# Filler matmuls on the tensor engine through the setup and key/value phases, into spare PSUM columns

A Trainium2 kernel in raw Bass, reviewed for correctness before it was run.

## The reference

~~~python
import numpy as np
import jax
import jax.numpy as jnp
def _softmax(x, axis=-1):
    return jax.nn.softmax(x, axis=axis)
def _gelu(x):
    return jax.nn.gelu(x, approximate=True)
def _silu(x):
    return jax.nn.silu(x)
def _sigmoid(x):
    return jax.nn.sigmoid(x)
def _layernorm(x, axis=-1, eps=1e-05):
    m = jnp.mean(x, axis=axis, keepdims=True)
    v = jnp.var(x, axis=axis, keepdims=True)
    return (x - m) / jnp.sqrt(v + eps)
def _scatter_add(tgt, idx, src, axis=0):
    return tgt.at[idx].add(src)
def _segment_sum(src, seg, n):
    return jax.ops.segment_sum(src, seg, n)
kernel_name = 'mk_gps_d1_gnn_r8_34b063'
def setup_inputs(seed: int=0):
    np.random.seed(seed)
    _w = jnp.asarray
    def _rec_inputs():
        import jax
        import jax.numpy as jnp
        _gk = jax.random.key(seed)
        x = -0.0002117 + 1 * jax.random.normal(jax.random.fold_in(_gk, 1), (6250, 256), jnp.float32)
        _s = jax.random.randint(jax.random.fold_in(_gk, 2), (100000,), 0, 6250, jnp.int32)
        _d = jax.random.randint(jax.random.fold_in(_gk, 3), (100000,), 0, 6250, jnp.int32)
        _loop = jnp.arange(6250, dtype=jnp.int32)
        src = jnp.concatenate([_s, _d, _loop])
        dst = jnp.concatenate([_d, _s, _loop])
        _o = jnp.argsort(dst, stable=True)
        src = src[_o]
        dst = dst[_o]
        return (x, src, dst)
    x, src, dst = _rec_inputs()
    def _L0_gnn_setup():
        import jax, jax.numpy as jnp
        import numpy as np
        N_NODES = 12500
        N_EDGES = 400000
        IN_FEAT = 256
        OUT_FEAT = 256
        EPS = 1e-12
        key = jax.random.key(seed)
        k1, k2, k3, k4, k5 = jax.random.split(key, 5)
        x = jax.random.normal(k1, (N_NODES, IN_FEAT), dtype=jnp.float32)
        W = jax.random.normal(k2, (IN_FEAT, OUT_FEAT), dtype=jnp.float32) / np.sqrt(IN_FEAT)
        b = jax.random.normal(k3, (OUT_FEAT,), dtype=jnp.float32) * 0.01
        src = jax.random.randint(k4, (N_EDGES,), 0, N_NODES, dtype=jnp.int32)
        dst = jax.random.randint(k5, (N_EDGES,), 0, N_NODES, dtype=jnp.int32)
        return {'x': x, 'W': W, 'b': b, 'src': src, 'dst': dst}
    _L0_gnn_all = _L0_gnn_setup()
    _L0_gnn_in = {k: v for k, v in _L0_gnn_all.items() if k in ('W', 'b')}
    del _L0_gnn_all
    def _L0_mix_setup():
        import jax, jax.numpy as jnp
        import numpy as np
        HEADS, DIM_HEAD = (8, 64)
        EPS = 1e-05
        def instance_norm(t):
            mu = jnp.mean(t, axis=-1, keepdims=True)
            var = jnp.mean((t - mu) ** 2, axis=-1, keepdims=True)
            return (t - mu) * jax.lax.rsqrt(var + EPS)
        key = jax.random.key(seed)
        k1, k2, k3, k4 = jax.random.split(key, 4)
        B, N, D = (8, 1024, 256)
        inner = HEADS * DIM_HEAD
        x = jax.random.normal(k1, (B, N, D), jnp.float32)
        w_qkv = jax.random.normal(k2, (3 * inner, D), jnp.float32) / np.sqrt(D).astype(np.float32)
        w_out = jax.random.normal(k3, (D, inner), jnp.float32) / np.sqrt(inner).astype(np.float32)
        b_out = 0.01 * jax.random.normal(k4, (D,), jnp.float32)
        return {'x': x, 'w_qkv': w_qkv, 'w_out': w_out, 'b_out': b_out}
    _L0_mix_all = _L0_mix_setup()
    _L0_mix_in = {k: v for k, v in _L0_mix_all.items() if k in ('w_qkv', 'w_out', 'b_out')}
    del _L0_mix_all
    def _L0_ffn_setup():
        import math
        import jax, jax.numpy as jnp
        import numpy as np
        CAPACITY_FACTOR = 1.25
        key = jax.random.key(seed)
        ks = jax.random.split(key, 5)
        B, L, D, F, E = (8, 1024, 256, 1024, 8)
        h = jax.random.normal(ks[0], (B, L, D), dtype=jnp.float32)
        gate_w = jax.random.normal(ks[1], (D, E), dtype=jnp.float32) * 0.02
        gate_b = jnp.zeros((E,), dtype=jnp.float32)
        w1 = jax.random.normal(ks[2], (E, D, F), dtype=jnp.float32) * (1.0 / math.sqrt(D))
        b1 = jnp.zeros((E, F), dtype=jnp.float32)
        w2 = jax.random.normal(ks[3], (E, F, D), dtype=jnp.float32) * (1.0 / math.sqrt(F))
        b2 = jnp.zeros((E, D), dtype=jnp.float32)
        return {'h': h, 'gate_w': gate_w, 'gate_b': gate_b, 'w1': w1, 'b1': b1, 'w2': w2, 'b2': b2}
    _L0_ffn_all = _L0_ffn_setup()
    _L0_ffn_in = {k: v for k, v in _L0_ffn_all.items() if k in ('gate_w', 'gate_b', 'w1', 'b1', 'w2', 'b2')}
    del _L0_ffn_all
    return {'x': x, 'src': src, 'dst': dst, 'L0_gnn_W': _L0_gnn_in['W'], 'L0_gnn_b': _L0_gnn_in['b'], 'L0_mix_w_qkv': _L0_mix_in['w_qkv'], 'L0_mix_w_out': _L0_mix_in['w_out'], 'L0_mix_b_out': _L0_mix_in['b_out'], 'L0_ffn_gate_w': _L0_ffn_in['gate_w'], 'L0_ffn_gate_b': _L0_ffn_in['gate_b'], 'L0_ffn_w1': _L0_ffn_in['w1'], 'L0_ffn_b1': _L0_ffn_in['b1'], 'L0_ffn_w2': _L0_ffn_in['w2'], 'L0_ffn_b2': _L0_ffn_in['b2']}
def reference(x, src, dst, L0_gnn_W, L0_gnn_b, L0_mix_w_qkv, L0_mix_w_out, L0_mix_b_out, L0_ffn_gate_w, L0_ffn_gate_b, L0_ffn_w1, L0_ffn_b1, L0_ffn_w2, L0_ffn_b2):
    import jax
    import jax.numpy as jnp
    def _L0_gnn_ref(x, W, b, src, dst):
        import jax, jax.numpy as jnp
        import numpy as np
        N_NODES = 12500
        N_EDGES = 400000
        IN_FEAT = 256
        OUT_FEAT = 256
        EPS = 1e-12
        N = x.shape[0]
        ones = jnp.ones(src.shape[0], dtype=x.dtype)
        deg_out = jnp.maximum(jax.ops.segment_sum(ones, src, num_segments=N), 1.0)
        deg_in = jnp.maximum(jax.ops.segment_sum(ones, dst, num_segments=N), 1.0)
        h = x * jax.lax.rsqrt(deg_out)[:, None]
        agg = jax.ops.segment_sum(h[src], dst, num_segments=N)
        h = agg * jax.lax.rsqrt(deg_in)[:, None]
        h = h @ W + b
        h = jax.nn.relu(h)
        nrm = jnp.maximum(jnp.linalg.norm(h, axis=1, keepdims=True), EPS)
        return h / nrm
    def _L0_mix_ref(x, w_qkv, w_out, b_out):
        import jax, jax.numpy as jnp
        import numpy as np
        HEADS, DIM_HEAD = (8, 64)
        EPS = 1e-05
        def instance_norm(t):
            mu = jnp.mean(t, axis=-1, keepdims=True)
            var = jnp.mean((t - mu) ** 2, axis=-1, keepdims=True)
            return (t - mu) * jax.lax.rsqrt(var + EPS)
        B, N, _ = x.shape
        H, Dh = (HEADS, DIM_HEAD)
        qkv = jnp.einsum('bnd,ed->bne', x, w_qkv)
        q, k, v = jnp.split(qkv, 3, axis=-1)
        def to_heads(t):
            return t.reshape(B, N, H, Dh).transpose(0, 2, 1, 3)
        q, k, v = (to_heads(q), to_heads(k), to_heads(v))
        k = instance_norm(k)
        v = instance_norm(v)
        dots = jnp.einsum('bhnd,bhne->bhde', k, v)
        out = jnp.einsum('bhnd,bhde->bhne', q, dots) / N
        out = out.transpose(0, 2, 1, 3).reshape(B, N, H * Dh)
        return jnp.einsum('bne,de->bnd', out, w_out) + b_out
    def _L0_ffn_ref(h, gate_w, gate_b, w1, b1, w2, b2):
        import math
        import jax, jax.numpy as jnp
        import numpy as np
        CAPACITY_FACTOR = 1.25
        B, L, D = h.shape
        E = gate_w.shape[1]
        T = B * L
        C = max(1, math.ceil(CAPACITY_FACTOR * T / E))
        x = h.reshape(T, D)
        logits = x @ gate_w + gate_b
        probs = jax.nn.softmax(logits, axis=-1)
        idx = jnp.argmax(probs, axis=-1)
        prb = jnp.take_along_axis(probs, idx[:, None], axis=1)[:, 0]
        one_hot = jax.nn.one_hot(idx, E, dtype=jnp.float32)
        pos = (jnp.cumsum(one_hot, axis=0) * one_hot).sum(-1).astype(jnp.int32) - 1
        kept = pos < C
        pos_safe = jnp.where(kept, pos, C)
        buf = jnp.zeros((E, C, D), dtype=h.dtype).at[idx, pos_safe].set(x, mode='drop')
        hmid = jax.nn.relu(jnp.einsum('ecd,edf->ecf', buf, w1) + b1[:, None, :])
        ybuf = jnp.einsum('ecf,efd->ecd', hmid, w2) + b2[:, None, :]
        pos_g = jnp.minimum(pos, C - 1)
        y_tok = ybuf[idx, pos_g] * (prb * kept)[:, None]
        y = y_tok.reshape(B, L, D)
        y = jnp.nan_to_num(y, nan=0.0, posinf=10000.0, neginf=-10000.0)
        return y
    xn = _layernorm(x, axis=-1)
    x = x + _L0_gnn_ref(xn, L0_gnn_W, L0_gnn_b, src, dst) + _L0_mix_ref(xn[None], L0_mix_w_qkv, L0_mix_w_out, L0_mix_b_out)[0]
    x = x + _L0_ffn_ref(_layernorm(x, axis=-1)[None], L0_ffn_gate_w, L0_ffn_gate_b, L0_ffn_w1, L0_ffn_b1, L0_ffn_w2, L0_ffn_b2)[0]
    return x
_drawn_inputs = setup_inputs
def setup_inputs(seed=0):
    import zlib
    import numpy as np
    out = dict(_drawn_inputs(seed))
    spreads = {'L0_ffn_gate_b': (0.0, 0.1), 'L0_ffn_b1': (0.0, 0.691), 'L0_ffn_b2': (0.0, 0.488)}
    factors = {'L0_gnn_b': 8.0, 'L0_mix_b_out': 4.807}
    for name, (base, spread) in spreads.items():
        noise = np.random.default_rng([zlib.crc32(name.encode()), seed]).standard_normal(out[name].shape)
        drawn = base * np.exp(spread * noise) if base else spread * noise
        out[name] = jnp.asarray(drawn.astype(out[name].dtype))
    for name, factor in factors.items():
        out[name] = (out[name] * factor).astype(out[name].dtype)
    return out
~~~

## The kernel before

This version passed the check below.

Parts that the change does not touch are left out, as marked.

~~~python
import concourse.bass as bass
import numpy as np
from concourse import mybir
from collections import namedtuple
from contextlib import ExitStack
F32 = mybir.dt.float32
F32R = mybir.dt.float32r
F16 = mybir.dt.float16
BF16 = mybir.dt.bfloat16
I32 = mybir.dt.int32
ALU = mybir.AluOpType
ACT = mybir.ActivationFunctionType
AX = mybir.AxisListType
P = 128
N = 6250
D = 256
DC = D // P
E = 206250
NB = -(-N // P)
NPAD = NB * P
LAST = N - (NB - 1) * P
EP = -(-E // P)
TAIL = E - (P - 1) * EP
HT = 32
NBE = NB + NB % 2
LOW = 64
HIGH = NPAD // LOW
HS = -(-EP // HT)
NT = HS * HT
HBUF = 2
HFIRST = 4
HLEAD = 1
ROW = 125
NROW = E // ROW
SC = 15
SP_ = NROW // SC
assert ROW * NROW == E and SC * SP_ == NROW and EP >= TAIL > 0
SLOT = 64
TILES = P // 2
CHUNK = 16
CG = CHUNK // 4
CHUNKS = TILES // CHUNK
GROUP = 4
SLOTS = TILES // GROUP
RING = 4
XMAX = E // SLOT + 1
H = 8
DH = 64
INNER = H * DH
IC = INNER // P
NE = 8
FF = 1024
FC = FF // P
CAP = -(-5 * N // (4 * NE))
CT = -(-CAP // P)
CROWS = CT * P
CLAST = CAP - (CT - 1) * P
CEVEN = -(-CAP // 2) * 2
HSCALE = 2048.0
TOKW = 2 * D
NQ = NB // 2
EPS = 1e-5
KV_C = 22
H_LATE = {KV_C: (21, 22, 23, *range(24, 35)), KV_C + 1: (*range(35, 40), *range(9)), NQ: (9, 10, 11, *range(40, NB))}
H_POOL = range(12, 21)
N_LATE = sum(len(t) for t in H_LATE.values())
H_TILES = 3
N_TILES = N_LATE - len(H_LATE[NQ]) + H_TILES
HPLACES = (0, 2)
assert HFIRST + HBUF + HBUF * KV_C + HLEAD == HS and KV_C + 2 == NQ
assert sorted((*H_POOL, *(t for ts in H_LATE.values() for t in ts))) == [*range(NB)]
assert all(t < 2 * q + 2 for q, ts in H_LATE.items() for t in ts)
G_PAIR, G_FIRST = 5, 3
EB = 7
ROW_PAIR = 3
assert 0 < NB % ROW_PAIR and 2 + NB // ROW_PAIR < KV_C
assert NB % EB == 0
KSTEP = 256.0
MIX_STEPS = 6
FIN_STEPS = MIX_STEPS + 1
GROUP_STEPS = 17
ROUTES = ((0, 8), (8, 15), (15, 21), (21, 23))
assert all(a[1] == b[0] for a, b in zip(ROUTES, ROUTES[1:])) and ROUTES[-1][1] == NQ - 1
ROUTE_W = 2 * max(b - a for a, b in ROUTES)
TINY = 1e-30
DG = D + NE
GROUPS = ((0, CT // 2), (CT // 2, CT // 4), (CT // 2 + CT // 4, CT - CT // 2 - CT // 4))
UPS = len(GROUPS) * FC
Y_STEPS = 2
NY = 4
NH = 4
XB = 6
GATHERED = (7, 13, 19)
LONE = NB - 3
Unit = namedtuple("Unit", "at blocks")
UNITS = [Unit(q, (2 * q, 2 * q + 1)) for q in GATHERED] + [Unit(NQ - 2, (LONE,))]
SUMMED = [b for u in UNITS for b in u.blocks]
GB = len(SUMMED)
GB_AT = [2 * i for i in range(len(UNITS))]
GROUNDS = 35
OVER = 2
REST = SLOT - GROUNDS
OVER_SLOT = 6
OVER_FROM, OVER_V = 3, 2 * REST + 2
OVER_ROWS_AT, OVER_ROWS_LONE = 30, 10
OVER_MARKS, OVER_SUMS, OVER_COPY = 16, 8, 5
GACC = 2
GSPACE = 24
GATHER_AT, GATHER_STEP = 2.5, 0.15
SCATTER_EACH, SCATTER_GROUPS = 3, 2
HG = 7
H_GROUPS = (3, 4, 0, 2, 5, 6, 1)
DENSE = [b for b in range(NB) if b not in SUMMED]
AT_POS = {b: p for p, b in enumerate(DENSE)}
assert NB % HG == 0 and HG * D <= 2048 and GROUNDS <= SLOT
ROWS_LATE = {1: 2, 2: 3}
# ... lines 117 to 124 left out
def build(nc, x, src, dst, gnn_w, gnn_b, w_qkv, w_out, b_out, gate_w, gate_b, w1, b1, w2, b2, out):
    ctx = ExitStack()
    def sb(name, shape, dt=F32):
        return ctx.enter_context(nc.sbuf_tensor(name, shape, dt))
    def sem(name):
        return ctx.enter_context(nc.semaphore(name))
    def dram(name, shape, dt=F32):
        return nc.dram_tensor(name, shape, dt, kind="Internal").ap()
# ... lines 133 to 138 left out
    def room(stack, name, shape, dt=F32):
        return stack.enter_context(nc.sbuf_tensor(name, shape, dt, side="right"))
# ... lines 141 to 153 left out
    ATN = NB * P // 2
    AT = [reg_a[:, k * ATN:(k + 1) * ATN].bitcast(F16).rearrange("p (h d) -> p h d", h=NB) for k in range(2)]
    HIN, LON = CHUNK * 2 * NB // 2, CHUNK * P // 2
# ... lines 157 to 165 left out
    WN = DC * FF
# ... lines 167 to 169 left out
    GXN = CT * TOKW
# ... lines 171 to 259 left out
    ident = sb("ident", [P, P])
    ident16 = sb("ident16", [P, P], F16)
    utri = sb("utri", [P, P])
    utri16, ones16 = sb("utri16", [P, P], F16), sb("ones16", [P, P], F16)
    ones = sb("ones", [P, P], BF16)
    zeros16 = sb("zeros16", [1, 512], F16)
# ... lines 266 to 301 left out
    OG = GB * OVER
# ... lines 303 to 314 left out
    over_mask = over_room(2 * OVER * REST).rearrange("p (g j) -> p g j", j=REST)
    over_found = over_room(4 * OVER * REST).rearrange("p (g w j) -> p g w j", w=2, j=REST)
    o = 2048
    over_rows = [over_room(2 * OVER * D).rearrange("p (m c d) -> p m c d", m=2, c=OVER) for _ in range(2)]
    assert o <= 4096
    over_sb = [rows[:, :, 0, :] for rows in over_rows]
    norm_bc, gnn_b_bc = sb("norm_bc", [P, D]), sb("gnn_b_bc", [P, D])
    mix_bc, b_out_bc = sb("mix_bc", [P, DG]), sb("b_out_bc", [P, D])
    gate_w_sb = sb("gate_w_sb", [P, DC, NE])
    gate_b_bc = sb("gate_b_bc", [P, NE])
    b1_cols = sb("b1_cols", [P, NE * FC])
    b2_all = [sb(f"b2_all{k}", [P, D]) for k in range(2)]
    ln_junk = [b_[:, :] for b_ in b2_all]
    xn_t = sb("xn_t", [P, 2, D])
    xnT_t = sb("xnT_t", [P, 2, 2, D], F16)
    x_t = sb("x_t", [P, 2, D])
    turned = (xnT_t, mix_hl[:, :, :, :].rearrange("p l c d -> p (l c d)")[:, 0:4 * D].rearrange(
        "p (l m d) -> p l m d", l=2, m=2))
    less16 = sb("less16", [P, P], F16)
    hid_full += [b_[:, :, :].rearrange("p m d -> p (m d)") for b_ in (x_t, xn_t)]
    gw_hl = x_t[:, :, :].rearrange("p m d -> p (m d)").bitcast(F16).rearrange("p (l c d) -> p l c d", l=2, c=DC)
    hist_sb = sb("hist_sb", [2 * LOW, HIGH])
    routed = sb("routed", [P, NE], F16)
    slot_prb = sb("slot_prb", [P, NE * CT])
    tokens = sb("tokens", [1, NE], I32)
    inv_acc = sb("inv_acc", [P, 2 * NE * CT])
    inv_i = sb("inv_i", [P, NE * CT], I32)
    inv_f = sb("inv_f", [P, NE * CT])
    inv_m = sb("inv_m", [P, NE * CT])
    take_idx, give_idx = ([sb(f"{n}_idx{k}", [P, CT], I32) for k in range(2)] for n in ("take", "give"))
    names = iter(range(320))
    def small(n=1):
        a = next(names)
        for _ in range(n - 1):
            next(names)
        return tiny[:, a:a + n]
    kv_var, kv_sd, kv_rs, kv_sc = small(32), small(32), small(32), small(16)
    kv_max, kv_inv, kv_eps = small(16), small(16), small(16)
    f_ss, f_nr, f_nc, f_rn, f_sd2, f_rstd = (small(2) for _ in range(6))
    f_bn = [small(6) for _ in range(2)]
    f_mv = small(4).rearrange("p (m s) -> p m s", s=2)
    bank = [ctx.enter_context(nc.psum_tensor(f"bank{k}", [P, 512], F32)) for k in range(8)]
    kv_ps = (bank[1:3], bank[5:7])
    dots_ps = bank[3]
    kvT_ps = bank[4]
    hw_ps = bank[0][:, 0:D]
    hist_ps = bank[7][0:2 * LOW, 0:HIGH]
    deg_ps = bank[7][:, 128:128 + NB]
    head_ps, end_ps = bank[0][:, 0:NB], bank[7][:, 192:192 + NB]
    degT_ps, more_ps = bank[7][0:NB, 256:384], bank[7][0:1, 384:384 + NB]
    wkv_n2, gw_n2 = bank[1:3], bank[3][:, 0:D]
    wT_ps = (*bank[1:7], bank[4])
    agg_ps = bank[0:2]
    tile_ps = [bank[k] for k in (2, 5, 6, 3)]
    key_ps = bank[4][:, 0:2 * TILES].rearrange("p (w t) -> p w t", w=2)
    inv_ps = bank[4][:, 256:256 + 2 * NE * CT]
    tp_ps = bank[7][:, :].bitcast(F16).rearrange("p (l m d) -> p l m d", l=2, m=2)
    mix_ps = bank[7][:, :].rearrange("p (m d) -> p m d", m=2)
    r_ps, m_ps, mix_n2 = (bank[1], bank[7]), bank[7], bank[7][:, 0:DG]
    gate_ps = bank[7][:, 0:2 * NE].rearrange("p (m e) -> p m e", m=2)
    total_ps = bank[2][:, 3 * NE:4 * NE]
    over_at_ps = bank[4][:, 128:128 + 2 * OVER * OVER_V].rearrange("p (g v) -> p g v", v=OVER_V)
    over_cum_ps = bank[4][:, 128:128 + GB]
    assert 128 + 2 * OVER * OVER_V <= 384
    over_ps = bank[7][:, :].rearrange("p (m d) -> p m d", m=2)
    cum_ps = bank[4][:, 384:384 + ROUTE_W * NE].rearrange("p (b e) -> p b e", e=NE)
    pads_set, src_in, head_in, pad_src = sem("pads_set"), sem("src_in"), sem("head_in"), sem("pad_src")
    consts, x_in, w_in, pool_c = sem("consts"), [sem(f"x_in{g}") for g in range(4)], sem("w_in"), sem("pool_c")
    w_in2, wkv_in = sem("w_in2"), sem("wkv_in")
    head_set, head_cnt, row_set, rows_in = (
        sem("head_set"), sem("head_cnt"), sem("row_set"), sem("rows_in"))
    rows_ok, sums_set = sem("rows_ok"), sem("sums_set")
    edge_set, end_ready, degin_set, degT_ready, more_set, more_out = (
        sem(n) for n in ("edge_set", "end_ready", "degin_set", "degT_ready", "more_set", "more_out"))
    slots_in, key_int = sem("slots_in"), sem("key_int")
    hi_set, hist_out, deg_ready = sem("hi_set"), sem("hist_out"), sem("deg_ready")
    wT_ready, wT_out = sem("wT_ready"), sem("wT_out")
    hot_ready, hot_used, hist_done = sem("hot_ready"), sem("hot_used"), sem("hist_done")
    deg_rt, deg_ok = sem("deg_rt"), sem("deg_ok")
    deg_set = sem("deg_set")
    ln_act, ln_var, ln_rec, ln_bias, xn_set = (sem(n) for n in ("ln_act", "ln_var", "ln_rec", "ln_bias", "xn_set"))
    edge_pool = sem("edge_pool")
    h_hi, h_lo, h_pool = sem("h_hi"), sem("h_lo"), sem("h_pool")
    dve_pre, gw_in = sem("dve_pre"), sem("gw_in")
    xnT_set, hw_ready, hw_out = sem("xnT_set"), sem("hw_ready"), sem("hw_out")
    passed, base_set, kv_v = sem("passed"), sem("base_set"), sem("kv_v")
    key_set, key_ready, key_out, tiles_set, tile_ready, tile_out = (
        sem(n) for n in ("key_set", "key_ready", "key_out", "tiles_set", "tile_ready", "tile_out"))
    agg_done, agg_out = sem("agg_done"), sem("agg_out")
    h_stored, idx_set, acc_out = sem("h_stored"), sem("idx_set"), sem("acc_out")
    x_done = sem("x_done")
    either = [sem(f"round_or_gather{n}") for n in range(9)]
    x_pool, x_in_s, x_dve, x_key, x_keyT, x_keyT_out, x_tiles, x_tile, x_tile_out = either
# ... lines 408 to 414 left out
    OVER_SET = 2 + len(UNITS)
# ... lines 416 to 419 left out
    WKV = {n: i + 1 for i, n in enumerate((
        "sq_set", "n2_ready", "norm_set", "norm_rt"))}
    unit_set, unit_hi, unit_lo = sem("unit_set"), sem("unit_hi"), sem("unit_lo")
    MIX = {n: i + 1 for i, n in enumerate((
# ... lines 424 to 481 left out
    XG = [(0, 4), (4, 20), (24, 24)]
    starts = finish_starts()
    gs_of = [g_alt if q % 2 else g_s for q in range(NQ)]
    KEYS_AT, MIX_AT = 2, 9
    GroupAt = namedtuple("GroupAt", "choose exps count route")
    GROUP_AT = GroupAt(0, 6, 8, 8)
# ... lines 488 to 696 left out
    def _(pool):
# ... lines 698 to 701 left out
        g.iota(iota_v[:, :], pattern=[[1, P]], base=0, channel_multiplier=0,
               allow_small_or_imprecise_dtypes=True).then_inc(consts, 1)
        g.memset(ones16[:, :], 1.0).then_inc(consts, 1)
        g.memset(zeros16[:, :], 0.0).then_inc(consts, 1)
        g.memset(ident[:, :], 0.0).then_inc(pool_c, 1)
# ... lines 707 to 722 left out
        pool.wait_ge(pool_c, 10)
        g.tensor_copy(ident16[:, :], ident[:, :]).then_inc(consts, 1)
        g.memset(eps[:, :], EPS).then_inc(consts, 1)
        g.memset(slots_free[:, :], 0.0).then_inc(pool_c, 1)
# ... lines 727 to 762 left out
        def pace():
            q, i = divmod(n_paced[0], G_PAIR)
            if i == 0:
                pool.wait_ge(hot_used, HBUF + HFIRST + HBUF - 1 + HBUF * q)
            if i == G_FIRST:
                pool.wait_ge(hot_used, HBUF + HFIRST + HBUF + HBUF * q)
            n_paced[0] += 1
        def rows_of(b0):
# ... lines 771 to 1314 left out
            def hidden(g):
                at = columns(g)
                w = at.stop - at.start
                for f in range(FC):
                    n = e * UPS + g * FC + f
                    act.wait_ge(hid_lo_set, n + 1)
                    act.wait_ge(up_ready, n + 1)
                    apart(act)
                    a.activation(hid_full[f % NH][:, 0:w], bank[f % 4][:, 0:w], ACT.Relu,
                                 bias=b1_cols[:, ds(e * FC + f, 1)]).then_inc(hid_full_set, 1)
                    act.wait_ge(hid_full_set, n + 5)
                    a.activation(hid_hi[:, f, at], hid_full[f % NH][:, 0:w], ACT.Copy).then_inc(hid_hi_set, 1)
                    if fixed(e, 0) and g == 0 and f in ROWS_LATE:
                        high_rows(0, (ROWS_LATE[f],))
            def scale(g):
                for c in range(GROUPS[g][0], sum(GROUPS[g])):
                    t = e * CT + c
                    w = min(P, CAP - c * P)
                    act.wait_ge(y_read, t + 3)
                    apart(act)
                    a.activation(y_sb[c % 2][0:w, :], y_sum[c % 2][0:w, :], ACT.Copy, scale=slot_prb[0:w, ds(t, 1)]
                                 ).then_inc(y_scaled, 1)
                    if g == 0 and more:
                        high_rows(e + 1, rows_behind(c))
            for g in range(len(GROUPS)):
                if_filled(act, count, g, lambda: hidden(g),
                          ((hid_full_set, e * UPS + (g * FC + 4), FC), (hid_hi_set, e * UPS + g * FC, FC)))
            if more:
                high_w1(e + 1)
            for g, (t0, n) in enumerate(GROUPS):
                if_filled(act, count, g, lambda: scale(g), ((y_scaled, e * CT + t0, n),))
            if more:
                act.wait_ge(down_ready, (e + 1) * CT)
                high_w2(e + 1)
        act.wait_ge(inv_set, 2)
        each_expert(act, expert)
    @block.tensor
    def _(pe):
        t_ = nc.tensor
        def transpose2(out_ps, rows):
            for c in range(DC):
                ins = t_.transpose(out_ps[:, c * P:(c + 1) * P], rows[:, c * P:(c + 1) * P], ident[:, :])
            return ins
        pe.sem_inc(hot_used, HBUF)
        pe.sem_inc(slot_used, 1)
        pe.sem_inc(x_done, 1)
        def weights(n):
            ps = wT_ps[n]
            if n == 6:
                pe.wait_ge(wT_out, 4)
                pe.wait_ge(kvT_out, 1)
                pe.wait_ge(xnT_set, 1)
            if n < 4:
                for m in range(2):
                    for c in range(DC):
                        ins = t_.matmul(ps[:, (2 * m + c) * P:(2 * m + c + 1) * P], wkv_nat[:, 2 * n + m, c * P:(c + 1) * P],
                                        center, start=True, stop=True)
            elif n < 6:
                for c in range(IC):
                    ins = t_.transpose(ps[:, c * P:(c + 1) * P], wout_nat[:, n - 4, c * P:(c + 1) * P], ident[:, :])
            else:
                ins = t_.transpose(ps[:, 0:NE * FC], b1_nat, ident[0:NE * FC, 0:NE * FC])
            ins.then_inc(wT_ready, 1)
        def hist(s, k, last=False):
            pe.wait_ge(hot_ready, s + 1)
            for t in range(HT):
                ins = t_.matmul(hist_ps[t % 2 * LOW:(t % 2 + 1) * LOW, :], oh_lo[k][:, t, :], oh_hi[k][:, t, :], start=False,
                                stop=last and t >= HT - 2)
            ins.then_inc(hist_done if last else hot_used, 1)
        def column_norms():
            pe.wait_ge(wT_out, 4)
            pe.wait_ge(wkv_prep, WKV["sq_set"])
            pe.wait_ge(consts, 20)
            for h in range(2):
                for c in range(DC):
                    t_.matmul(wkv_n2[h][:, :], ones[:, :], wkv_sq[:, c, h * INNER:(h + 1) * INNER], start=(c == 0),
                              stop=(c == DC - 1))
            for c in range(DC):
                ins = t_.matmul(gw_n2, ones[:, :], gw_sq[:, c, :], start=(c == 0), stop=(c == DC - 1))
            ins.then_inc(wkv_prep, 1)
        def early_steps():
            pe.wait_ge(consts, 3)
            t_.matmul(hist_ps, zeros16[:, 0:2 * LOW], zeros16[:, 0:HIGH], start=True, stop=False)
            pe.wait_ge(consts, 6)
            pe.wait_ge(pool_c, 11)
            pe.wait_ge(wkv_in, 16)
            for n in range(4):
                weights(n)
            pe.wait_ge(head_set, 1)
            for t in range(16):
                t_.matmul(head_ps, head_lo[:, t, :], head_eq[:, t, 0:NB], start=(t == 0), stop=False)
            for t in range(16):
                ins = t_.matmul(head_ps, ones16[0:SP_, :], head_lt[:, t, 0:NB], start=False, stop=(t == 15))
            ins.then_inc(head_cnt, 1)
            for s in range(HFIRST):
                hist(s, s % HBUF)
                if s == 1:
                    column_norms()
                    pe.wait_ge(w_in, 32)
                    for n in range(4, 6):
                        weights(n)
                if s == 2:
                    tiles_T(0)
                if s == 3:
                    pe.wait_ge(consts, 21)
                    tiles_less(0, 0)
            pe.wait_ge(wkv_prep, WKV["norm_set"])
            t_.matmul(dots_ps[:, :], zeros16[:, 0:P], zeros16[:, 0:512], start=True, stop=False).then_inc(dots_done, 2)
            weights(6)
        def tiles_T(q):
            w = blocks_of(q)
            pe.wait_ge(xn_set, q + 1)
            if fixed(q, NQ):
                pe.wait_ge(key_out, 1)
            for m in range(w):
                for c in range(DC):
                    ins = t_.matmul(kvT_ps[:, m * D + c * P:m * D + (c + 1) * P], xn_t[:, m, c * P:(c + 1) * P], ident[:, :],
                                    is_transpose=True, start=(m + c == 0), stop=True, skip_group_check=True)
            ins.then_inc(kvT_ready, 1)
        def tiles_less(q, k):
            w = blocks_of(q)
            pe.wait_ge(kvT_out, q + 1)
            t_.matmul(kvT_ps[:, 0:w * D], less16[:, :], turned[k][:, 0, 0:w, :].rearrange("p m d -> p (m d)"),
                      start=False, stop=True, skip_group_check=True).then_inc(kvT_ready, 1)
        HALVES = ((0, 0), (0, 1), (1, 0))
        def thirds(out_ps, m, right, left=xnT_t, begun=False):
            for n, (lx, lw) in enumerate(HALVES):
                for c in range(DC):
                    ins = t_.matmul(out_ps, left[:, lx, m, c * P:(c + 1) * P], right(lw, c), start=(n + c == 0 and not begun),
                                    stop=(n == 2 and c == DC - 1))
            return ins
        def kv_rows(q, k, m):
            if m == 0:
                pe.wait_ge(xnT_set, q + 1)
            for h in range(2):
                if fixed(q, 0) and m == 0:
                    pe.wait_ge(unit_lo, h + 1)
                thirds(kv_ps[m][h][:, :], m, lambda l, c: wkv_hl[:, l, c, head_cols(h)], turned[k]).then_inc(kv_ready, 1)
        def hw_rows(q, k, m):
            if fixed(q, 0) and m == 0:
                pe.wait_ge(unit_lo, 3)
            else:
                pe.wait_ge(hw_out, q * 2 + m)
            thirds(hw_ps, m, lambda l, c: gw_hl[:, l, c, :], turned[k]).then_inc(hw_ready, 1)
        def kv_sums(q, m):
            pe.wait_ge(k_out, q * 2 + m + 1)
            pe.wait_ge(v_out, q * 2 + m + 1)
            for h in range(H):
                at = slice(h * DH, (h + 1) * DH)
                ins = t_.matmul(dots_ps[h % 2 * DH:(h % 2 + 1) * DH, at], v_sb[:, m, at], k_sb[:, m, at], start=False,
                                stop=(fixed(q, NQ) and h >= H - 2))
            ins.then_inc(dots_done, 1)
        def kv_pair(q, k, beside):
            kv_rows(q, k, 0)
            hw_rows(q, k, 0)
            if not fixed(q, 0):
                kv_sums(q - 1, 1)
            beside(0)
            if not fixed(q, NQ):
                if fixed(q, 0):
                    pe.wait_ge(wT_out, 7)
                kv_rows(q, k, 1)
                tiles_T(q + 1)
                hw_rows(q, k, 1)
                beside(1)
                kv_sums(q, 0)
                tiles_less(q + 1, 1 - k)
                beside(2)
                beside(3)
        def hist_pair(q, k=0):
            def beside(place):
                if place not in HPLACES:
                    return
                n = HPLACES.index(place)
                if fixed(q, 0):
                    for s in range(HFIRST + 2 * n, HFIRST + 2 * n + 2):
                        hist(s, s % HBUF)
                else:
                    hist(q * HBUF + (HFIRST + HBUF + n), (HFIRST + n) % HBUF)
            kv_pair(q, k, beside)
        def degrees():
            pe.wait_ge(hist_out, 1)
            for half in range(2):
                ins = t_.matmul(deg_ps[half * LOW:(half + 1) * LOW, :], fold, hist_sb[:, half:HIGH:2], start=True, stop=True)
            ins.then_inc(deg_ready, 1)
            pe.wait_ge(edge_set, NB // EB)
            t_.matmul(end_ps, next_row, edge_0[:, 0:NB], start=True, stop=False)
            t_.matmul(end_ps, next_col, edge_0[:, 1:NB + 1], start=False, stop=True).then_inc(end_ready, 1)
        def keys_T(lo, hi):
            for w, of in enumerate((lo, hi)):
                for half in range(2):
                    ins = t_.matmul(key_ps[half * 64:half * 64 + 64, w, :], of, ident16[:, half * 64:half * 64 + 64],
                                    start=True, stop=True)
            return ins
        def block_keys(b, k):
            pe.wait_ge(key_set, b + 1)
            keys_T(key_t[k][:, 0, :], key_t[k][:, 1, :]).then_inc(key_ready, 1)
        def late_pair(q, k):
            def beside(n):
                if (q, n) == (KV_C, 0):
                    for s in range(HS - HLEAD, HS):
                        hist(s, s % HBUF, s == HS - 1)
                if (q, n) == (KV_C, 1):
                    degrees()
                if (q, n) == (KV_C, 3):
                    pe.wait_ge(degin_set, 1)
                    t_.transpose(degT_ps, deg_in[:, :], ident[:, :]).then_inc(degT_ready, 1)
                if (q, n) == (NQ - 1, 0):
                    block_keys(0, 0)
                    pe.wait_ge(more_set, 1)
                    t_.matmul(more_ps, more_r[:, :], utri[0:NB, 0:NB], start=True, stop=True).then_inc(degT_ready, 1)
            kv_pair(q, k, beside)
        kv_phase(pe, early_steps, hist_pair, late_pair)
        pe.wait_ge(w_in2, 80)
        def prepare(b, s):
            if (b, s) == (0, 2):
                pe.wait_ge(mix_prep, MIX["bd_set"])
            if (b, s) == (0, 5):
                pe.wait_ge(more_out, 1)
                for c in range(IC):
                    ins = t_.matmul(r_ps[c // 2][:, c % 2 * D:(c % 2 + 1) * D], bd_sb[:, c, :], woutT[:, c, :],
                                    start=True, stop=True)
                ins.then_inc(mix_prep, 1)
            if (b, s) == (0, 12):
                pe.wait_ge(mix_prep, MIX["r_out"])
                for d in range(DC):
                    for c in range(IC):
                        ins = t_.matmul(m_ps[:, d * D:(d + 1) * D], wq[:, c, d * P:(d + 1) * P], r_sb[:, c, :],
                                        start=(c == 0), stop=(c == IC - 1))
                ins.then_inc(mix_prep, 1)
            if (b, s) == (1, 10):
                pe.wait_ge(mix_prep, MIX["mix_sq_set"])
                for c in range(DC):
                    ins = t_.matmul(mix_n2, ones[:, :], mix_sq[:, c, :], start=(c == 0), stop=(c == DC - 1))
                ins.then_inc(mix_prep, 1)
        def build(c, s, bk):
            for i in range(GROUP):
                ins = t_.matmul(tile_ps[bk][:, i * 2 * NB:(i + 1) * 2 * NB], lo_ring[c][:, s % CG * GROUP + i, :],
                                hi_ring[c][:, s % CG * GROUP + i, :], start=True, stop=True)
            return ins
        def sum_up(k, parts, first=False, last=False):
            for h in parts:
                for half in range(2):
                    ins = t_.matmul(agg_ps[k][:, 0:D], AT[k][:, h, :], h_all[:, half, h, :],
                                    start=(first and h + half == 0), stop=(last and h == NB - 1 and half == 1))
            return ins
        def more(b, k, rounds):
            def work(r):
                pe.wait_ge(x_key, r + 1)
                pe.wait_ge(key_out, NB if fixed(b, NB - 1) or fixed(b, NB - 2) else b + 3)
                apart(pe)
                keys_T(x_keys[:, 0, :], x_keys[:, 1, :]).then_inc(x_keyT, 1)
                pe.wait_ge(tile_out, NB * SLOTS + len(tile_ps) if fixed(b, NB - 1) else b * SLOTS + (2 * SLOTS + len(tile_ps)))
                for s in range(SLOTS):
                    if s % CG == 0:
                        pe.wait_ge(x_tiles, r * CHUNKS + (s // CG + 1))
# ... lines 1571 to 1618 left out
        def second(q, s):
            w, o = blocks_of(q), fin_of(q)
            if s == 10:
                pe.wait_ge(fin_xn2_lo, q + 1)
                for l in range(2):
                    for m in range(w):
                        for c in range(DC):
                            at = slice(c * P, (c + 1) * P)
                            ins = t_.transpose(o.tp_ps[:, l, m, at], o.xn2_hl[:, l, m, at], ident16[:, :])
                ins.then_inc(fin_xn2T, 1)
            if s == 13:
# ... lines 1630 to 1639 left out
        def group(i, keys=None):
# ... lines 1641 to 1644 left out
            for d in range(1, w):
                t_.matmul(cum_ps[:, d:w, :], ones16[:, :], g_hot[:, 0:w - d, :], start=False, stop=False)
            t_.matmul(cum_ps[:, 0:w, :], ones16[:, :], g_routed[:, 0:w, :], start=False, stop=True).then_inc(route_cum, 1)
            if keys is None and i < len(ROUTES) - 1:
                pe.wait_ge(slot_hot, i + 1)
        def last_count():
            o = last_route
            pe.wait_ge(route_hot, len(ROUTES) + 1)
            t_.matmul(total_ps, ones16[:, :], routed[:, :], start=True, stop=False)
            for m in range(3):
                t_.matmul(total_ps, ones16[:, :], o.hot[:, m, :], start=False, stop=(m == 2))
            for m in range(3):
                t_.matmul(o.cum_ps[:, m, :], utri16[:, :], o.hot[:, m, :], start=True, stop=False)
                for j in range(m):
                    t_.matmul(o.cum_ps[:, m, :], ones16[:, :], o.hot[:, j, :], start=False, stop=False)
                ins = t_.matmul(o.cum_ps[:, m, :], ones16[:, :], routed[:, :], start=False, stop=True)
            ins.then_inc(route_cum, 1)
        def last_place():
            o = last_route
            pe.wait_ge(slot_hot, len(ROUTES) + 1)
            for m in range(3):
                ins = t_.matmul(inv_ps, o.low_hot[:, m, :], o.high_val[:, m, :], start=(m == 0), stop=(m == 2))
            ins.then_inc(slot_used, 1)
        def busy(n, k=0):
            for _ in range(n):
                t_.matmul(bank[1 - k][:, :], ones16[:, :], mix_hl[:, 0].rearrange("p c d -> p (c d)")[:, 0:512],
                          start=True, stop=True)
        def tail(k, lone):
            if lone:
                pe.wait_ge(tile_out, NB * SLOTS + len(tile_ps))
                pe.wait_ge(agg_out, NB)
                parts = [range(n * NB // 4, (n + 1) * NB // 4) for n in range(4)]
                sum_up(k, parts[0], True)
                second(NQ - 2, 10)
                sum_up(k, parts[1])
                second(NQ - 2, 13)
                first(NQ - 1, 6)
                sum_up(k, parts[2])
                first(NQ, 6)
                group(len(ROUTES) - 1)
                sum_up(k, parts[3], last=True).then_inc(agg_done, 1)
            else:
                last_rounds = rounds_of(pe, NB - 1)
                first(NQ - 1, 6)
                group(len(ROUTES) - 1)
                pe.wait_ge(tile_out, NB * SLOTS + len(tile_ps))
                pe.wait_ge(agg_out, NB)
                sum_up(k, range(NB // 2), True)
                first(NQ, 6)
                sum_up(k, range(NB // 2, NB))
                more(NB - 1, k, last_rounds)
            second(NQ - 1, 10)
            busy(6, k)
            second(NQ - 1, 13)
            busy(10, k)
            second(NQ, 10)
            busy(2, k)
            second(NQ, 13)
            busy(7, k)
            last_count()
            busy(12, k)
            last_place()
            busy(30, k)
        def last_sums():
            kv_sums(NQ, 0)
        pe.wait_ge(more_out, 1)
        def sparse():
            pe.wait_ge(tile_ready, 3 * SLOTS)
            pe.sem_inc(tile_ready, GB * SLOTS)
            pe.wait_ge(key_ready, 4)
            pe.sem_inc(key_ready, GB)
            pe.wait_ge(agg_done, 2)
            pe.sem_inc(agg_done, GB)
            def over_counts(b):
                pe.wait_ge(key_out, b + 2)
                pe.wait_ge(over_set, 1)
                t_.matmul(over_cum_ps, utri16[:, :], over_n, start=True, stop=True).then_inc(over_pe, 1)
            def over_places(b, i):
                pe.wait_ge(key_out, b + 2)
                for m in range(len(UNITS[i].blocks)):
                    for c in range(OVER):
                        n = GB_AT[i] + m
                        ins = t_.matmul(over_at_ps[:, m * OVER + c, :], over_sel[:, n * OVER + c, :], over_vals[:, n, :],
                                        start=True, stop=True)
                ins.then_inc(over_pe, 1)
            def over_sums(i):
                w = len(UNITS[i].blocks)
                pe.wait_ge(over_set, OVER_SET + 1 + 2 * i)
                pe.wait_ge(over_row_in, 16 * OVER * (GB_AT[i] + w))
                pe.wait_ge(fin_dve, (UNITS[i].at - 1) * FIN_STEPS + 1)
                for m in range(w):
                    for c in range(OVER):
                        ins = t_.matmul(over_ps[:, m, :], over_oh[:, m, c, :], over_rows[i % 2][:, m, c, :], start=(c == 0),
                                        stop=(c == OVER - 1))
                ins.then_inc(over_pe, 1)
            for p in range(3, len(DENSE)):
                b = p + GB
                for s in range(SLOTS):
                    for i, unit in enumerate(UNITS):
                        if p * SLOTS + s == starts[unit.at] - OVER_SUMS:
                            over_sums(i)
                    def fin(place_):
                        if place_ < 0 and OVER_FROM < p <= OVER_FROM + 1 + len(UNITS):
                            pe.wait_ge(over_set, 1 + p - OVER_FROM)
                        if place_ < 0 and p - 1 in group_pos:
                            pe.wait_ge(slot_hot, group_pos.index(p - 1) + 1)
                    gnn_slot(b, p % 2, s, fin, False)
                    if (p, s) == (OVER_FROM, OVER_SLOT):
                        over_counts(b)
                    if OVER_FROM < p <= OVER_FROM + len(UNITS) and s == OVER_SLOT:
                        over_places(b, p - OVER_FROM - 1)
# ... lines 1756 to 1825 left out
    def _(dve):
# ... lines 1827 to 1861 left out
        def early_steps():
            wkv_heads = wkv_f.rearrange("p c (h d) -> p c h d", d=DH)
            for s in range(HFIRST + HLEAD):
                hot(s, s % HBUF)
                if s == 1:
# ... lines 1867 to 1936 left out
        def hist_pair(q, _=0):
            def beside(place):
                if place not in HPLACES:
                    return
                k, first = HPLACES.index(place), HFIRST + HLEAD
                if fixed(q, 0):
                    for s in range(first + 2 * k, first + 2 * k + 2):
# ... lines 1944 to 2558 left out
_INS = ['x', 'src', 'dst', 'L0_gnn_W', 'L0_gnn_b', 'L0_mix_w_qkv', 'L0_mix_w_out', 'L0_mix_b_out',
        'L0_ffn_gate_w', 'L0_ffn_gate_b', 'L0_ffn_w1', 'L0_ffn_b1', 'L0_ffn_w2', 'L0_ffn_b2']
def kernel(**inputs):
# ... lines 2562 to 2566 left out
    for name in _INS:
        a = _np.ascontiguousarray(inputs[name])
        arrays[f"in_{name}"] = a
        args.append(nc.dram_tensor(f"in_{name}", a.shape, mybir.dt.from_np(a.dtype), kind="ExternalInput").ap())
    args.append(nc.dram_tensor("out_0", (N, D), F32, kind="ExternalOutput").ap())
# ... lines 2572 to 2575 left out
~~~

## The change

The tensor engine's clock drops when the array sits idle, so the change fills its waiting gaps in the early, histogram, late and last-sum stages with throwaway matmuls. A helper `idle(n)` multiplies the constants `ones16` and `ident16` into `idle_ps`, 128 columns of bank 0 beside `hw_ps` that nothing reads. The counts are fitted to the gaps, so that the real matmuls after each wait run at the full rate. Results and semaphore counts are meant to stay as they were.

~~~diff
--- before.py
+++ after.py
@@ -357,8 +357,9 @@
     kv_ps = (bank[1:3], bank[5:7])
     dots_ps = bank[3]
     kvT_ps = bank[4]
     hw_ps = bank[0][:, 0:D]
+    idle_ps = bank[0][:, D:D + P]
     hist_ps = bank[7][0:2 * LOW, 0:HIGH]
     deg_ps = bank[7][:, 128:128 + NB]
     head_ps, end_ps = bank[0][:, 0:NB], bank[7][:, 192:192 + NB]
     degT_ps, more_ps = bank[7][0:NB, 256:384], bank[7][0:1, 384:384 + NB]
@@ -1357,8 +1358,11 @@
             return ins
         pe.sem_inc(hot_used, HBUF)
         pe.sem_inc(slot_used, 1)
         pe.sem_inc(x_done, 1)
+        def idle(n):
+            for _ in range(n):
+                t_.matmul(idle_ps, ones16[:, :], ident16[:, :], start=True, stop=True)
         def weights(n):
             ps = wT_ps[n]
             if n == 6:
                 pe.wait_ge(wT_out, 4)
@@ -1408,24 +1412,29 @@
             ins.then_inc(head_cnt, 1)
             for s in range(HFIRST):
                 hist(s, s % HBUF)
                 if s == 1:
+                    idle(32)
                     column_norms()
                     pe.wait_ge(w_in, 32)
                     for n in range(4, 6):
                         weights(n)
                 if s == 2:
+                    idle(10)
                     tiles_T(0)
+                    idle(12)
                 if s == 3:
                     pe.wait_ge(consts, 21)
                     tiles_less(0, 0)
+                    idle(24)
             pe.wait_ge(wkv_prep, WKV["norm_set"])
             t_.matmul(dots_ps[:, :], zeros16[:, 0:P], zeros16[:, 0:512], start=True, stop=False).then_inc(dots_done, 2)
             weights(6)
         def tiles_T(q):
             w = blocks_of(q)
             pe.wait_ge(xn_set, q + 1)
             if fixed(q, NQ):
+                idle(72)
                 pe.wait_ge(key_out, 1)
             for m in range(w):
                 for c in range(DC):
                     ins = t_.matmul(kvT_ps[:, m * D + c * P:m * D + (c + 1) * P], xn_t[:, m, c * P:(c + 1) * P], ident[:, :],
@@ -1451,8 +1460,9 @@
                     pe.wait_ge(unit_lo, h + 1)
                 thirds(kv_ps[m][h][:, :], m, lambda l, c: wkv_hl[:, l, c, head_cols(h)], turned[k]).then_inc(kv_ready, 1)
         def hw_rows(q, k, m):
             if fixed(q, 0) and m == 0:
+                idle(36)
                 pe.wait_ge(unit_lo, 3)
             else:
                 pe.wait_ge(hw_out, q * 2 + m)
             thirds(hw_ps, m, lambda l, c: gw_hl[:, l, c, :], turned[k]).then_inc(hw_ready, 1)
@@ -1488,8 +1498,10 @@
                 n = HPLACES.index(place)
                 if fixed(q, 0):
                     for s in range(HFIRST + 2 * n, HFIRST + 2 * n + 2):
                         hist(s, s % HBUF)
+                        if s == HFIRST:
+                            idle(20)
                 else:
                     hist(q * HBUF + (HFIRST + HBUF + n), (HFIRST + n) % HBUF)
             kv_pair(q, k, beside)
         def degrees():
@@ -1520,8 +1532,9 @@
                     pe.wait_ge(degin_set, 1)
                     t_.transpose(degT_ps, deg_in[:, :], ident[:, :]).then_inc(degT_ready, 1)
                 if (q, n) == (NQ - 1, 0):
                     block_keys(0, 0)
+                    idle(64)
                     pe.wait_ge(more_set, 1)
                     t_.matmul(more_ps, more_r[:, :], utri[0:NB, 0:NB], start=True, stop=True).then_inc(degT_ready, 1)
             kv_pair(q, k, beside)
         kv_phase(pe, early_steps, hist_pair, late_pair)
@@ -1705,8 +1718,9 @@
             busy(12, k)
             last_place()
             busy(30, k)
         def last_sums():
+            idle(56)
             kv_sums(NQ, 0)
         pe.wait_ge(more_out, 1)
         def sparse():
             pe.wait_ge(tile_ready, 3 * SLOTS)
~~~

## The check

The check is the build for the chip, then a run in the instruction-level simulator with its race detector on. The run must end, and the outputs must be finite and agree with the reference within bounds. The ways it can end:

A. it passes
B. a data race: two accesses to the same memory (SBUF, PSUM or DRAM) that nothing orders, a PSUM bank conflict among them
C. a semaphore race: a wait that different increments can meet, or an increment or clear that is not ordered with a wait and can change what the wait sees
D. deadlock or hang: instructions wait on each other for ever, whether the build finds the cycle, the simulator stops, or the run times out
E. NaN or inf turns up in an output or on the way
F. wrong values: finite, but they differ from the reference by more than the check allows
G. a read of memory that was never written or still holds another tile's data, or an access out of bounds
H. the build refuses the kernel: no space, an operand or instruction that the hardware rules do not allow, or a check of the builder such as low-precision accumulation
I. the chip stops the program with an error

## The review, before the run

**Bank 0, the new writer.** `idle_ps = bank[0][:, D:D + P]` is columns 256 to 383 on all 128 partitions. `head_ps` (columns 0 to 48), `hw_ps` (columns 0 to 255) and `agg_ps[0]` share that bank. No byte overlaps the first two. The Trainium skill's PSUM page, however, sets the hazard by bank and quadrant: a tensor write beside a Vector or Scalar read of the same bank collides, disjoint columns included. Each `idle` therefore needs every pending read of bank 0 ordered before it.

**`idle(20)` in `hist_pair`, q = 0.** `kv_pair` runs `hw_rows(q, k, 0)`, which ends in `then_inc(hw_ready, 1)`, and then `beside(0)`.
- For q = 0 that is `hist(4)`, then `idle(20)`, then `hist(5)`.
- `hist(4)` waits for `hot_ready` ≥ 5. The DVE's `early_steps` reaches that with `range(HFIRST + HLEAD)` = 5 hots, before its pair work begins.
- The first wait on the evacuation is `pe.wait_ge(hw_out, q * 2 + m)` in `hw_rows(0, k, 1)`, which comes later.
- Between `hw_ready` = 1 and that wait, another engine reads `hw_ps` while PE writes the same bank 20 times. No visible line orders the two.

**`idle(64)` and `idle(72)` at q = NQ-1.** Both follow `hw_rows(NQ-1, k, 0)` and precede the wait for `hw_out` ≥ 2(NQ-1)+1.
- The waits between are `k_out` and `v_out` of the previous pair, `key_set`, `more_set` and `xn_set`. None names the `hw_ps` reader.
- They help only if one of them is posted behind that read, by that same engine or through a chain of waits.

**`idle(56)` in `last_sums`.** This is the same question for the read of `hw_rows(NQ, k, 0)`. `more_out` is not a `hw_out` wait.

**`idle(32)` in `early_steps`.** `head_ps` is handed over by `head_cnt`. PE then waits only on `hot_ready` ≥ 2 before `idle(32)`. The reader of `head_ps` is not shown, so this is another possible unordered pair.

**Does the code treat a shared bank as a hazard?** It does elsewhere. `over_counts` writes columns 128 onward of bank 4, disjoint from `key_ps` at 0 to 127, yet first does `pe.wait_ge(key_out, b + 2)`. `fin` waits on `over_set` or `slot_hot` before the next keys. Byte addresses alone would not need that `key_out` wait. Counter-evidence is `degrees()`: it writes `end_ps` in bank 7 soon after publishing `deg_ps` there, with only `edge_set` between. That is clean at bank level only if hidden order exists.

**Accumulation bits.** `start=True` clears the written bits of all of bank 0.
- `head_ps` closes with `stop=(t == 15)` before the first filler.
- Each `thirds` into `hw_ps` is contiguous on PE.
- The histogram (bank 7) and dots (bank 3) groups stay open, but in other banks.
- `last_sums` must finish before bank 3 becomes `tile_ps[3]`, so no aggregation group should yet be open in bank 0. Wrong sums look unlikely.

**Operands.** `early_steps` waits for `consts` ≥ 6 and `pool_c` ≥ 11. The pool writes `ident16` with its fourth `consts` increment, and `ones16` with its second. Both operands are fp16, and the output is 128 fp32 columns inside one bank. This is safe.

**Semaphores and liveness.** `idle` has no increment and no wait, so every count is unchanged. The fillers delay PE by a few microseconds and add no cycle. This is safe.

**Build and numerics.** The shapes are legal, the group is self-contained, and the products are finite and never read. This is safe.

**Least trusted place:** `idle(20)` after `hist(4)`, where bank 0 holds a freshly published `hw_ps` and nothing waits for `hw_out`.

Chances: A 0.35, B 0.56, C 0.01, D 0.01, E 0.01, F 0.03, G 0.01, H 0.01, I 0.01.

Forecast: B

## The result

The version failed with a data race.

~~~text
PsumBankConflict: PSUM bank conflict (core 0): PE WRITE(bank0) and the earlier DVE READ(bank0) both use PSUM bank 0, partitions 0-31, and nothing orders them: the earlier instruction is DVE instruction #19 and engine PE is only synchronized with DVE instructions through #18. Two engines may not access one 2048-byte PSUM bank within the same 32-partition quadrant at the same time, reads included and whether or not their bytes overlap (here partitions 0-127 on DVE and 0-127 on PE): the bank is one single-ported RAM per partition and the hardware does not arbitrate. On trn2 the NEFF runs to completion and NRT reports TRAINIUM_NC_ERROR_TYPE_PSUM_COLLISION (NRT_EXEC_COMPLETED_WITH_ERR, code 1004), a colliding read can return corrupted data and a colliding Activation or DVE write is mostly dropped; measured for every pairing of a PE write, an Activation read or write and a DVE read or write in one block, clean across quadrants and across banks. Order the two with a semaphore wait, or put them on different banks. (neuron-cc's scheduler fences such pairs, in a pass concourse does not run; Tile serializes the accesses to each PSUM bank.)
Prior Instruction I-34091 : DVE TensorScalarPtr wait:S[head_cnt]>=1 out=[dt.float32@row_f_set:[[49, 128], [1, 49]]] in=[dt.float32@bank0_set:[[512, 128], [1, 49]], -1, 0] op0=AluOpType.add reverse0=False op1=AluOpType.max reverse1=False apply_transpose=False is_tensor_scalar_addr=False is_scalar_tensor_tensor=False is_tensor_tensor_scan=False negate_second_output=False  update:S[dve_pre]++1
Current Instruction I-11814 :  PE Matmult out=[dt.float32@bank0_set+256:[[512, 128], [1, 128]]] in=[dt.float16@ident16_set:[[128, 128], [1, 128]], dt.float16@ones16_set:[[128, 128], [1, 128]]] start_tensor_calc=True stop_tensor_calc=True tile_size=(128, 128) tile_position=(0, 0) 
~~~

## The repair

A later version passed the same check. Against the failing version:

~~~diff
--- before.py
+++ after.py
@@ -352,19 +352,19 @@
     kv_max, kv_inv, kv_eps = small(16), small(16), small(16)
     f_ss, f_nr, f_nc, f_rn, f_sd2, f_rstd = (small(2) for _ in range(6))
     f_bn = [small(6) for _ in range(2)]
     f_mv = small(4).rearrange("p (m s) -> p m s", s=2)
     bank = [ctx.enter_context(nc.psum_tensor(f"bank{k}", [P, 512], F32)) for k in range(8)]
     kv_ps = (bank[1:3], bank[5:7])
     dots_ps = bank[3]
     kvT_ps = bank[4]
     hw_ps = bank[0][:, 0:D]
-    idle_ps = bank[0][:, D:D + P]
+    idle_ps = bank[0][:, 0:P]
     hist_ps = bank[7][0:2 * LOW, 0:HIGH]
     deg_ps = bank[7][:, 128:128 + NB]
     head_ps, end_ps = bank[0][:, 0:NB], bank[7][:, 192:192 + NB]
     degT_ps, more_ps = bank[7][0:NB, 256:384], bank[7][0:1, 384:384 + NB]
     wkv_n2, gw_n2 = bank[1:3], bank[3][:, 0:D]
     wT_ps = (*bank[1:7], bank[4])
     agg_ps = bank[0:2]
     tile_ps = [bank[k] for k in (2, 5, 6, 3)]
     key_ps = bank[4][:, 0:2 * TILES].rearrange("p (w t) -> p w t", w=2)
@@ -1353,21 +1353,21 @@
     def _(pe):
         t_ = nc.tensor
         def transpose2(out_ps, rows):
             for c in range(DC):
                 ins = t_.transpose(out_ps[:, c * P:(c + 1) * P], rows[:, c * P:(c + 1) * P], ident[:, :])
             return ins
         pe.sem_inc(hot_used, HBUF)
         pe.sem_inc(slot_used, 1)
         pe.sem_inc(x_done, 1)
-        def idle(n):
+        def idle(n, ps=idle_ps):
             for _ in range(n):
-                t_.matmul(idle_ps, ones16[:, :], ident16[:, :], start=True, stop=True)
+                t_.matmul(ps, ones16[:, :], ident16[:, :], start=True, stop=True)
         def weights(n):
             ps = wT_ps[n]
             if n == 6:
                 pe.wait_ge(wT_out, 4)
                 pe.wait_ge(kvT_out, 1)
                 pe.wait_ge(xnT_set, 1)
             if n < 4:
                 for m in range(2):
                     for c in range(DC):
@@ -1407,18 +1407,19 @@
             pe.wait_ge(head_set, 1)
             for t in range(16):
                 t_.matmul(head_ps, head_lo[:, t, :], head_eq[:, t, 0:NB], start=(t == 0), stop=False)
             for t in range(16):
                 ins = t_.matmul(head_ps, ones16[0:SP_, :], head_lt[:, t, 0:NB], start=False, stop=(t == 15))
             ins.then_inc(head_cnt, 1)
             for s in range(HFIRST):
                 hist(s, s % HBUF)
                 if s == 1:
+                    pe.wait_ge(row_set, 1)
                     idle(32)
                     column_norms()
                     pe.wait_ge(w_in, 32)
                     for n in range(4, 6):
                         weights(n)
                 if s == 2:
                     idle(10)
                     tiles_T(0)
                     idle(12)
@@ -1427,18 +1428,19 @@
                     tiles_less(0, 0)
                     idle(24)
             pe.wait_ge(wkv_prep, WKV["norm_set"])
             t_.matmul(dots_ps[:, :], zeros16[:, 0:P], zeros16[:, 0:512], start=True, stop=False).then_inc(dots_done, 2)
             weights(6)
         def tiles_T(q):
             w = blocks_of(q)
             pe.wait_ge(xn_set, q + 1)
             if fixed(q, NQ):
+                pe.wait_ge(hw_out, NB - 2)
                 idle(72)
                 pe.wait_ge(key_out, 1)
             for m in range(w):
                 for c in range(DC):
                     ins = t_.matmul(kvT_ps[:, m * D + c * P:m * D + (c + 1) * P], xn_t[:, m, c * P:(c + 1) * P], ident[:, :],
                                     is_transpose=True, start=(m + c == 0), stop=True, skip_group_check=True)
             ins.then_inc(kvT_ready, 1)
         def tiles_less(q, k):
             w = blocks_of(q)
@@ -1494,18 +1496,19 @@
         def hist_pair(q, k=0):
             def beside(place):
                 if place not in HPLACES:
                     return
                 n = HPLACES.index(place)
                 if fixed(q, 0):
                     for s in range(HFIRST + 2 * n, HFIRST + 2 * n + 2):
                         hist(s, s % HBUF)
                         if s == HFIRST:
+                            pe.wait_ge(hw_out, 1)
                             idle(20)
                 else:
                     hist(q * HBUF + (HFIRST + HBUF + n), (HFIRST + n) % HBUF)
             kv_pair(q, k, beside)
         def degrees():
             pe.wait_ge(hist_out, 1)
             for half in range(2):
                 ins = t_.matmul(deg_ps[half * LOW:(half + 1) * LOW, :], fold, hist_sb[:, half:HIGH:2], start=True, stop=True)
             ins.then_inc(deg_ready, 1)
@@ -1527,19 +1530,19 @@
                     for s in range(HS - HLEAD, HS):
                         hist(s, s % HBUF, s == HS - 1)
                 if (q, n) == (KV_C, 1):
                     degrees()
                 if (q, n) == (KV_C, 3):
                     pe.wait_ge(degin_set, 1)
                     t_.transpose(degT_ps, deg_in[:, :], ident[:, :]).then_inc(degT_ready, 1)
                 if (q, n) == (NQ - 1, 0):
                     block_keys(0, 0)
-                    idle(64)
+                    idle(64, bank[5][:, 0:P])
                     pe.wait_ge(more_set, 1)
                     t_.matmul(more_ps, more_r[:, :], utri[0:NB, 0:NB], start=True, stop=True).then_inc(degT_ready, 1)
             kv_pair(q, k, beside)
         kv_phase(pe, early_steps, hist_pair, late_pair)
         pe.wait_ge(w_in2, 80)
         def prepare(b, s):
             if (b, s) == (0, 2):
                 pe.wait_ge(mix_prep, MIX["bd_set"])
             if (b, s) == (0, 5):
@@ -1713,18 +1716,19 @@
             second(NQ, 10)
             busy(2, k)
             second(NQ, 13)
             busy(7, k)
             last_count()
             busy(12, k)
             last_place()
             busy(30, k)
         def last_sums():
+            pe.wait_ge(hw_out, NB)
             idle(56)
             kv_sums(NQ, 0)
         pe.wait_ge(more_out, 1)
         def sparse():
             pe.wait_ge(tile_ready, 3 * SLOTS)
             pe.sem_inc(tile_ready, GB * SLOTS)
             pe.wait_ge(key_ready, 4)
             pe.sem_inc(key_ready, GB)
             pe.wait_ge(agg_done, 2)
~~~

## Which parts matter

Each of these was run through the same check:

- the repair without its part at lines 361 to 361 (from `idle_ps = bank[0][:, D:D + P]`) of the failing version: passed the check
- the repair without its part at lines 1436 to 1436 (from `idle(72)`) of the failing version: passed the check
- only the part of the repair at lines 1416 to 1416 (from `idle(32)`) of the failing version: failed with a data race ("PsumBankConflict: PSUM bank conflict (core 0): PE WRITE(bank0) and the earlier Activation READ(bank0) both use PSUM bank 0, partitions 0-31, and nothing orders them: the earlier instruction is Activation instruction #33 and engine PE is only synchronized with Activation instructions through #24. Two engines may not access one 2048-byte PSUM bank within the same 32-partition quadrant at the same time, reads included and whether or not their bytes overlap (here partitions 0-127 on Activation and 0-127 on PE): the bank is one single-ported RAM per partition")
- the repair without its part at lines 1503 to 1503 (from `idle(20)`) of the failing version: failed with a data race ("PsumBankConflict: PSUM bank conflict (core 0): PE WRITE(bank0) and the earlier Activation READ(bank0) both use PSUM bank 0, partitions 0-31, and nothing orders them: the earlier instruction is Activation instruction #33 and engine PE is only synchronized with Activation instructions through #24. Two engines may not access one 2048-byte PSUM bank within the same 32-partition quadrant at the same time, reads included and whether or not their bytes overlap (here partitions 0-127 on Activation and 0-127 on PE): the bank is one single-ported RAM per partition")
- the repair without its part at lines 1536 to 1722 (from `idle(64)`) of the failing version: failed with a data race ("PsumBankConflict: PSUM bank conflict (core 0): Activation READ(bank0) and the earlier PE WRITE(bank0) both use PSUM bank 0, partitions 0-31, and nothing orders them: the earlier instruction is PE instruction #3201 and engine Activation is only synchronized with PE instructions through #3162. Two engines may not access one 2048-byte PSUM bank within the same 32-partition quadrant at the same time, reads included and whether or not their bytes overlap (here partitions 0-127 on PE and 0-127 on Activation): the bank is one single-ported RAM per partition and")
- only the part of the repair at lines 361 to 361 (from `idle_ps = bank[0][:, D:D + P]`) of the failing version: failed with a data race, as before

## Why

**Fault.** `idle_ps = bank[0][:, D:D + P]` is unread space, but it lies in bank 0, which also holds `head_ps` and `hw_ps`. The fillers stand ahead of the waits that had ordered the other engines' bank-0 reads before PE's next write there. Columns 256–383 share no byte with those reads, but the rule goes by bank and quadrant.

**The printed message.** In `early_steps`:
- PE finishes `head_ps` with `then_inc(head_cnt, 1)`.
- It then runs `hist(0)` and `hist(1)`, waiting only for `hot_ready` ≥ 2, and starts `idle(32)`.
- DVE instruction #19 waits for `head_cnt` and reads `bank0` columns 0–48 into `row_f`.
- PE is ordered with DVE only through #18, so nothing orders #19 before the fillers.

In the version before the change, PE's next write to bank 0 was `hw_rows(0, k, 0)`, behind `pe.wait_ge(unit_lo, 3)`. The filler comes earlier.

**Repair, by the runs.**
- `pe.wait_ge(row_set, 1)` before `idle(32)`: alone, it replaces the DVE conflict with an Activation one. That places the first fault at `idle(32)`. The line posting `row_set` is left out; the changed message shows it comes after the read.
- `pe.wait_ge(hw_out, 1)` before `idle(20)`: removing it from the repair gives the same Activation #33 message as the run above. After `hw_rows(0, k, 0)` publishes `hw_ps`, only this wait orders its reader before the filler.
- Lines 1536 to 1722 together: without them an Activation read conflicts with PE #3201, while Activation is ordered only through PE #3162.

**Counting #3201.** Count PE matmuls and transposes, taking the left-out `kv_phase` to add none:
- early steps 276;
- pair 0, 233;
- pairs 1–21, 21 × 121 = 2541;
- pair 22, 94.

That makes 3144. In pair 23, `kv_rows` (12) and `hw_rows` (6) end exactly at #3162, the matmul that increments `hw_ready`. Then `kv_sums` takes 8 and `block_keys` 4, so `idle(64)` is #3175 to #3238. #3201 is its 27th filler. Here the write precedes the read, but the pair is equally unordered.

`idle(64, bank[5][:, 0:P])` takes this filler off bank 0. Bank 5 is `kv_ps[1][0]`, and the preceding `kv_sums(q - 1, 1)` waits for the previous pair's `k_out` and `v_out`. The `ps=idle_ps` parameter only serves this call.

**Parts not needed.** Moving `idle_ps` to `0:P` does nothing for this check: the repair passes without it, and alone it fails as before. `pe.wait_ge(hw_out, NB - 2)` before `idle(72)` is not needed either. Some existing order covers it, and which one is not shown.

The needed parts are a cure: they add real order or use another bank, and silence nothing.

**Not settled.** `pe.wait_ge(hw_out, NB)` before `idle(56)` was only removed together with the `idle(64)` change. Whether it is needed alone was not run. The repair without only the `row_set` wait was not run either.

## On a chip

It can do harm on a chip: the Trainium skill's page "PSUM — Partial Sum Buffer" reports that a tensor write overlapping a Vector or Scalar read in one bank and quadrant raises `PSUM_COLLISION` (status 1004), and that colliding reads mostly return wrong data, disjoint columns included. That takes an actual overlap in time; the check shows only that nothing orders the two, and no chip run is shown.

## The review in hindsight

The review forecast B, and the deciding step was right: the hazard goes by bank and quadrant, so each `idle` needs every pending bank-0 read ordered before it. Three of its suspects were confirmed: `idle(32)`, `idle(20)`, and by the count above `idle(64)`.

The ranking did not match the order of the reports. It trusted `idle(20)` least and called `idle(32)` only "another possible unordered pair". Yet `idle(32)` comes earlier in PE's code. Between `then_inc(head_cnt, 1)` and that filler the only waits are for `hot_ready`, and `head_cnt` exists to release some reader. The check reported that one first.

It treated `idle(64)` and `idle(72)` as one case. The repair passes without the wait before `idle(72)`. The waits for `more_set` and, in `tiles_T`, for `xn_set` stand between the two fillers, so the two had different orders to weigh.

It did not examine `idle(10)`, `idle(12)`, `idle(24)` or `idle(36)`, which also write bank 0. They needed no repair of their own, but that was not worked out.

## What to carry to other kernels

Unused columns of a PSUM bank are not free space: a matmul there needs order against every other engine's access to that bank and quadrant. When filler work is put into an engine's waiting gaps, list the bank's published results and find, for each, the wait that proves its reader is done before the filler begins. A filler placed ahead of an existing wait loses that wait's protection. Look for a wait on the evacuation to put before it, or for a bank that the preceding waits already show to be drained. Check as well that no accumulation group is open in that bank, because `start=True` clears the written bits of the whole bank in the quadrants it writes.
